# A change to a kernel

A Trainium2 kernel in raw Bass. Each change is traced through the code before it is run; then its result is given, and at the end why.

## The inputs

From the reference program:

~~~python
kernel_name = 'mk_decoder_preln_d1_seqx_r4_b41b0b'
~~~

The reference program's inputs, by name, type and shape:

~~~text
x: float32 [2, 512, 512]
ctx_2048: float32 [2, 1024, 512]
L0_attn_Wq: float32 [512, 512]
L0_attn_Wk: float32 [512, 512]
L0_attn_Wv: float32 [512, 512]
L0_attn_Wo: float32 [512, 512]
L0_attn_gamma: float32 [32]
L0_attn_beta: float32 [32]
L0_xattn_Wq: float32 [512, 512]
L0_xattn_bq: float32 [512]
L0_xattn_Wkv: float32 [512, 1024]
L0_xattn_bkv: float32 [1024]
L0_xattn_Wp: float32 [512, 512]
L0_xattn_bp: float32 [512]
L0_ffn_gate_w: float32 [8, 512]
L0_ffn_w1: float32 [8, 352, 512]
L0_ffn_w2: float32 [8, 352, 512]
L0_ffn_w3: float32 [8, 512, 352]
L0_ffn_sw1: float32 [704, 512]
L0_ffn_sw2: float32 [704, 512]
L0_ffn_sw3: float32 [512, 704]
~~~

## The kernel

This version passes the check below. Parts that the changes do not touch are left out, as marked.

~~~python
from contextlib import ExitStack
from math import log
import concourse.bass as bass
from concourse import mybir
F32 = mybir.dt.float32
F32R = mybir.dt.float32r
BF16 = mybir.dt.bfloat16
F16 = mybir.dt.float16
U8 = mybir.dt.uint8
U32 = mybir.dt.uint32
I32 = mybir.dt.int32
ALU = mybir.AluOpType
# ... lines 13 to 15 left out
P = 128
# ... lines 17 to 19 left out
H, D = 16, 32
# ... lines 21 to 24 left out
KEYS = 2 * 1024
KT = KEYS // P
# ... lines 27 to 36 left out
def constants(nc, ctx):
# ... lines 38 to 42 left out
    ident16 = sb("ident16", [P, P], F16)
# ... lines 44 to 47 left out
    with nc.Block(no_gpsimd_drain=True) as block:
        @block.gpsimd
        def _(pool):
# ... lines 51 to 61 left out
            nc.gpsimd.tensor_copy(ident16[:, :], ident[:, :]).then_inc(made, 1)
            pool.wait_ge(made, 6)
    return x_res, (ident, mask, minus_half, minus_one, ident16, ident_bf)
# ... lines 65 to 71 left out
def self_attention(nc, x_dram, w_dram, gamma_dram, beta_dram, ctxT_dram, raw0, raw0_in, wkv_dram, wkv_in, stage, x_res,
                   ident, mask, minus_half, slots_dram, mv_out):
    with ExitStack() as ctx:
# ... lines 75 to 79 left out
        def sem(name):
            made.append(ctx.enter_context(nc.semaphore("sa_" + name)))
            return made[-1]
# ... lines 83 to 146 left out
        av_ok = sem("av_ok")
# ... lines 148 to 162 left out
        ROUNDS = [slice(0, 1), slice(1, 2), slice(2, 4), slice(4, 6), slice(6, TT)]
# ... lines 164 to 170 left out
        def _(sp):
            def load_x(i, tiles):
                sp.dma_start(x_res[:, tiles, :], x_tiles[:, tiles, :]).then_inc(x_in[i], 16)
# ... lines 174 to 193 left out
            sp.wait_ge(av_ok, B * HG * BT)
# ... lines 195 to 197 left out
        def _(pool):
# ... lines 199 to 202 left out
            def power(r):
                pool.wait_ge(ve_ok, r + 1)
                tiles = ROUNDS[r]
                pool.tensor_tensor(rstd[:, tiles], ve[:, tiles], minus_half[:, tiles], ALU.pow).then_inc(rstd_ok, 1)
# ... lines 207 to 233 left out
        def _(act):
            nc.scalar.dma_start(gam[:, :], gamma_dram.partition_broadcast(P)).then_inc(gb_in, 16)
            nc.scalar.dma_start(bet[:, :], beta_dram.partition_broadcast(P)).then_inc(gb_in, 16)
            def high_weights(m, i):
# ... lines 238 to 241 left out
                nc.scalar.copy(w_hi[:, m, 2 * i:2 * i + 2, :], halves(m)[i]).then_inc(w_hi_ok, 1)
            def high_wo():
                act.wait_ge(w_in[4], 16)
                nc.scalar.copy(w_hi[:, 3, :, :], w_raw[:, 3, :, :]).then_inc(w_hi_ok, 1)
            def read_z(n):
                act.wait_ge(zT_ok, n + 1)
                nc.scalar.copy(row_halves(z_hi[:, n % 2, :, :].rearrange("p k n -> p (k n)"), CK),
                               row_halves(tb[turn_of("z", n) % 2][:, :], CK)).then_inc(zhi_ok, 1)
            def read_v(n):
                act.wait_ge(qkv_ok, 3 * n + 3)
                nc.scalar.copy(v[:, n, :], pj[(3 * n + 2) % 2][:, :]).then_inc(v_read, 1)
            def read_qkT(n):
                for i, (what, dst) in enumerate((("q", qT), ("k", kT))):
                    act.wait_ge(qkT_ok, 2 * n + i + 1)
                    nc.scalar.copy(dst[:, :, n % BT * P:(n % BT + 1) * P],
# ... lines 257 to 265 left out
            def squares(n):
                for part in range(PARTS):
                    if n:
                        act.wait_ge(av_ok, (n - 1) * BT + (BT if part == PARTS - 1 else part + 1))
# ... lines 270 to 275 left out
            nc.scalar.copy(root[:, 0, 0:2], eps[:, :])
# ... lines 277 to 321 left out
        def _(v_):
# ... lines 323 to 327 left out
            def statistics(r):
                tiles = ROUNDS[r]
                v_.wait_ge(x_in[r], 16)
                for t in range(tiles.start, tiles.stop):
                    link(nc.vector.bn_stats(stats[:, t % 2, :], x_res[:, t, :]))
                    link(nc.vector.bn_aggr(mv[:, t, :], stats[:, t % 2, :]))
                nc.vector.tensor_scalar(ve[:, tiles], mv[:, tiles, 1], LN_EPS, None, ALU.add).then_inc(ve_ok, 1)
# ... lines 335 to 375 left out
            def take_sums(n):
                v_.wait_ge(av_ok, BT * (n + 1))
# ... lines 378 to 466 left out
        def _(pe):
# ... lines 468 to 524 left out
            def values(step):
# ... lines 526 to 529 left out
                for kt in ((0,), (1,), (2, 3))[part]:
# ... lines 531 to 539 left out
                    ins.then_inc(av_ok, 1)
            def attention(b, tiles):
# ... lines 542 to 548 left out
                pe.wait_ge(v_read, tiles)
                pe.wait_ge(qk_read, 2 * tiles)
# ... lines 551 to 603 left out
def there(n, count):
    return not isinstance(n, int) or 0 <= n < count
def at_least(n, first):
    return not isinstance(n, int) or n >= first
# ... lines 608 to 610 left out
def keys_values_queries(nc, ctxT_dram, raw0, raw0_in, wkv_in, wq_dram, wq_in, wq_views, bkv_dram, bq_dram, w_hi, w_lo, k_parts,
# ... lines 612 to 614 left out
    with ExitStack() as ctx:
# ... lines 616 to 619 left out
        def sem(name):
            return ctx.enter_context(nc.semaphore("ck_" + name))
# ... lines 622 to 686 left out
        def tiles(engine, step_of):
# ... lines 688 to 715 left out
        def _(pool):
# ... lines 717 to 720 left out
            def key_rests(u, n):
                pool.wait_ge(kint_ok, n + 1)
                if at_least(n, 1):
# ... lines 724 to 726 left out
                if at_least(n, 2):
# ... lines 728 to 738 left out
            tiles(pool, step_of)
# ... lines 740 to 756 left out
        def _(act):
            def high_context(t, n, turn):
                if t % BLOCK_TILES == 0:
                    act.wait_ge(raw_in[t // BLOCK_TILES], 16 * turn + 16)
                if at_least(n, 2):
                    act.wait_ge(v_ok, n - 1)
                nc.scalar.copy(c_hi[:, t % 2, :, :], raw_tile(t)).then_inc(chi_ok, 1)
            def high_weights(m, ks):
                act.wait_ge(wkv_in[m], 16)
                nc.scalar.copy(w_hi[:, ks, m * C:(m + 1) * C], wkv_part(v_raw, m)[:, ks, :]).then_inc(whi_ok, 1)
            def keep_keys(u, n):
                act.wait_ge(tr_ok, n + 1)
                pairs = k_parts[0:3 * D, :, :].rearrange("p h (c two) -> p h two c", two=2)
                nc.scalar.copy(pairs[:, :, u, bass.ds((n - u) * (P // 2), P)], tr[u][:, :, :]).then_inc(tr_read, 1)
            def high_keys(u, n):
                act.wait_ge(kq_ok, n + 1)
                nc.scalar.copy(parts[:, u, :, 0, :], kq[:, :, :]).then_inc(hi_ok, 1)
            def middle_keys(u, n):
                act.wait_ge(rest_ok, n + 1)
                nc.scalar.copy(parts[:, u, :, 1, :], rest[:, u, :, :]).then_inc(mid_ok, 1)
            def high_z(c):
# ... lines 778 to 782 left out
                nc.scalar.copy(c_hi[:, c % 2, :, :], row_halves(vb[c % 2][:, :], CK)).then_inc(zhi_ok, 1)
            def triple(c):
                act.wait_ge(q1_ok, c + 1)
                act.wait_ge(tr_ok, KT + c - 1)
                nc.scalar.copy(parts[:, c % 2, :, :, :], q1[:, c % 2, :, :].unsqueeze(2).broadcast_to([P, H, 3, D]))\
                    .then_inc(q3_ok, 1)
            def keep_queries(c):
                act.wait_ge(tr_ok, KT + c + 1)
                nc.scalar.copy(q_int[0:3 * D, c, :, :], tr[c % 2][:, :, :]).then_inc(tr_read, 1)
            def step_of(t, n, turn):
                u = t % 2
                if not (isinstance(n, int) and n < 2):
# ... lines 795 to 800 left out
                if isinstance(n, int) and n == LOOP_TILES - 1:
                    act.wait_ge(wq_in, 16)
                    nc.scalar.copy(wq_hi[:, :, :], wq_raw[:, :, :]).then_inc(wq_hi_ok, 1)
# ... lines 804 to 808 left out
            tiles(act, step_of)
# ... lines 810 to 831 left out
        def _(v_):
# ... lines 833 to 837 left out
            def quantise_keys(u, n):
# ... lines 839 to 843 left out
                if at_least(n, 1):
# ... lines 845 to 849 left out
                if at_least(n, 2):
# ... lines 851 to 876 left out
            def step_of(t, n, turn):
# ... lines 878 to 880 left out
                turn_done = t == LOOP_TILES - 1 and not (isinstance(n, int) and n == KT - 1)
                if turn_done:
                    v_.wait_ge(vf_ok, n + 1)
                    if not isinstance(n, int):
# ... lines 885 to 887 left out
                if turn_done:
                    if isinstance(n, int):
# ... lines 890 to 893 left out
                if isinstance(n, int) and n < LOOP_TILES:
                    statistics(BT + n, 2 * n)
                elif isinstance(n, int) and n == LAST:
                    nc.vector.tensor_scalar(ve[:, :], mv[:, :, 1], LN_EPS, None, ALU.add).then_inc(ve_ok, 1)
                    nc.vector.tensor_scalar(nmean[:, :], mv[:, :, 0], -1.0, None, ALU.mult).then_inc(ve_ok, 1)
                if isinstance(n, int) and LAST <= n < LAST + 2:
# ... lines 900 to 937 left out
            tiles(v_, step_of)
# ... lines 939 to 960 left out
        def _(pe):
            def keys(u, n):
                pe.wait_ge(clo_ok, n + 1)
                if at_least(n, 2):
# ... lines 965 to 981 left out
            def values(u, n):
                if at_least(n, 2):
# ... lines 984 to 991 left out
            def turn(u, n):
                if at_least(n, 2):
                    pe.wait_ge(tr_read, n - 1)
                for h in range(H):
                    ins = nc.tensor.transpose(tr[u][:, h, :], parts[:, u, h, :, :].rearrange("p a d -> p (a d)"),
                                              ident_bf[:, :])
                ins.then_inc(tr_ok, 1)
            def turn_keys(u, n):
                pe.wait_ge(lo_ok, n + 1)
                turn(u, n)
            def turn_queries(c):
                pe.wait_ge(q3_ok, c + 1)
                turn(c % 2, KT + c)
            def turn_z(c):
                pe.wait_ge(z_ok, c + 1)
                if c < 2:
                    pe.wait_ge(vf_ok, KT - 1 + c)
                else:
                    pe.wait_ge(zlo_ok, c - 1)
                for k in range(CK):
                    ins = nc.tensor.transpose(vb[c % 2][:, k * P:(k + 1) * P], z[:, c % 2, k * P:(k + 1) * P], ident[:, :])
                ins.then_inc(zT_ok, 1)
            def queries(c):
                pe.wait_ge(zlo_ok, c + 1)
                if c < 2:
                    pe.wait_ge(kf_ok, KT - 1 + c)
                else:
                    pe.wait_ge(qf_ok, c - 1)
                pe.wait_ge(wq_lo_ok, 2)
                for k in range(CK):
                    for j, (a, w) in enumerate(((c_hi, wq_hi), (c_lo, wq_hi), (c_hi, wq_lo))):
                        ins = nc.tensor.matmul(kb[c % 2][:, :], a[:, c % 2, k, :], w[:, k, :],
                                               start=(k == 0 and j == 0), stop=(k == CK - 1 and j == 2))
                ins.then_inc(pq_ok, 1)
            def step_of(t, n, turn):
                u = t % 2
                first = isinstance(n, int) and n == 0
                if first:
                    first_keys()
                else:
                    keys(u, n)
                if isinstance(n, int) and n == KT - 1:
                    turn_z(0)
                values(u, n)
                if there(n - 2, KT):
                    turn_keys(u, n - 2)
            tiles(pe, step_of)
            turn_z(1)
            for c in range(TT):
                queries(c)
                if c + 2 < TT:
                    turn_z(c + 2)
                if c < 2:
                    turn_keys(c, KT - 2 + c)
                else:
                    turn_queries(c - 2)
            turn_queries(TT - 2)
            turn_queries(TT - 1)
FRONT = 3 * 512
BACK = KEYS - FRONT
PAIR_TILES = KEYS // (2 * P)
WORDS = KEYS // 4
def cross_scores(nc, k_parts, v_raw, v_rstep, v_int, q_int, q_step, q_nstep, o_raw, z_sum, wp_dram, bp_dram, wp, ident16,
                 p_int, pairs, pT, p_step, v_step, minus_one, x_res, used_before, ff_dram, ff_raw, ff_in):
    with ExitStack() as ctx:
        def sb(name, shape, dt):
            return ctx.enter_context(nc.sbuf_tensor(name, shape, dt))
        def psum(name, shape, dt):
            return ctx.enter_context(nc.psum_tensor(name, shape, dt))
        def sem(name):
            return ctx.enter_context(nc.semaphore("cs_" + name))
        top = sb("cs_top", [P, 2, 2], F32)
        top1 = sb("cs_top1", [P, 2], F32)
        step_now = sb("cs_step_now", [P, H], F32)
        nstep_now = sb("cs_nstep_now", [P, H], F32)
        z_now = sb("cs_z_now", [P, H, 2], F32)
        bias = sb("cs_bias", [P, 2], F32)
        table = sb("cs_table", [P, 1], F32)
        s = psum("cs_s", [P, 2 * FRONT + BACK], F32)
        s_a = [s[:, 0:FRONT], s[:, KEYS:KEYS + FRONT]]
        s_b = s[:, FRONT:KEYS]
# ... lines 1073 to 1078 stand in the diff
        ea_ok = sem("ea_ok")
        eb_ok = sem("eb_ok")
# ... lines 1081 to 1086 stand in the diff
        v_scaled = sem("v_scaled")
        v_own = sem("v_own")
        v_shifted = sem("v_shifted")
        v_done = sem("v_done")
        top_ok = sem("top_ok")
        low_heads = sem("low_heads")
        high_heads = sem("high_heads")
        sums_kept = sem("sums_kept")
        w_in = sem("w_in")
        whi_ok = sem("whi_ok")
        wlo_ok = sem("wlo_ok")
        xb_ok = sem("xb_ok")
        scaled = sem("scaled")
        block = ctx.enter_context(nc.Block(no_gpsimd_drain=True))
        UNITS = TT * H
        LAG = 3
        def units(engine, step):
            for h in range(H - 1):
                step(0, h, h)
            with engine.Fori(0, TT - 1) as t:
                step(t, H - 1, t * H + H - 1)
                for h in range(H - 1):
                    step(t + 1, h, t * H + H + h)
            step(TT - 1, H - 1, UNITS - 1)
            for n in range(UNITS, UNITS + LAG + 1):
                step(TT, n - UNITS, n)
        def exists(n):
            return not isinstance(n, int) or 0 <= n < UNITS
        w_raw, w_hi, w_lo, bias_p = wp
        HH = H // 2
        @block.sync
        def _(sp):
            sp.wait_ge(v_done, H)
            sp.dma_start(w_raw, wp_dram.rearrange("(k p) n -> p k n", p=P)).then_inc(w_in, 16)
            sp.dma_start(bias_p[:, :], bp_dram.partition_broadcast(P)).then_inc(w_in, 16)
            sp.wait_ge(wlo_ok, CK)
            for c in range(RAW):
                sp.dma_start(ff_raw[:, c, :], ff_dram[c, :, :]).then_inc(ff_in[c], 16)
        @block.gpsimd
        def _(pool):
            def steps_of(t, heads, ready):
                nc.gpsimd.tensor_copy(step_now[:, heads], q_step[:, t, heads]).then_inc(ready, 1)
                nc.gpsimd.tensor_copy(nstep_now[:, heads], q_nstep[:, t, heads]).then_inc(ready, 1)
            def sums_of(t, heads, ready):
                nc.gpsimd.tensor_copy(z_sum[:, t, heads, :], z_now[:, heads, :]).then_inc(ready, 1)
            def next_low(t):
                pool.wait_ge(ea_ok, (t - 1) * H + HH)
                steps_of(t, slice(0, HH), low_heads)
                sums_of(t - 1, slice(0, HH), low_heads)
            def next_high(t):
                pool.wait_ge(ea_ok, t * H)
                steps_of(t, slice(HH, H), high_heads)
                sums_of(t - 1, slice(HH, H), high_heads)
            def quantise_values(h):
                of_head = v_raw[:, :, h * D:(h + 1) * D]
                if h < SELF_SCALED:
                    nc.gpsimd.tensor_tensor(of_head, of_head, v_rstep[:, h * D:(h + 1) * D].unsqueeze(1).broadcast_to([P, KT, D]),
                                            ALU.mult).then_inc(v_own, 1)
                    pool.wait_ge(v_own, h + 1)
                else:
                    pool.wait_ge(v_scaled, h - SELF_SCALED + 1)
                nc.gpsimd.tensor_scalar(of_head, of_head, 1.0, MAGIC, ALU.mult, ALU.add).then_inc(v_shifted, 1)
                pool.wait_ge(v_shifted, h + 1)
                nc.gpsimd.tensor_scalar(v_int[:, :, h * D:(h + 1) * D], of_head, -MAGIC, 1.0, ALU.add, ALU.mult)\
                    .then_inc(v_done, 1)
            def unpack(n):
                keys = pairs[:, n % 2, :].bitcast(U8).rearrange("p (b q two) -> p two b q", b=PAIR_TILES, two=2)
                tiles = pT[:, n % 2, :, :].rearrange("p (b two) q -> p two b q", two=2)
# ... lines 1155 to 1161 stand in the diff
                    pool.wait_ge(w_in, 32)
                nc.gpsimd.tensor_copy(w_hi[:, k, :], w_raw[:, k, :]).then_inc(whi_ok, 1)
            def weight_rests(k):
                pool.wait_ge(whi_ok, k + 1)
                nc.gpsimd.tensor_tensor(w_lo[:, k, :], w_raw[:, k, :], w_hi[:, k, :].bitcast(F32), ALU.subtract).then_inc(wlo_ok, 1)
            def add_bias(t):
                nc.gpsimd.tensor_tensor(x_res[:, t, :], x_res[:, t, :], bias_p[:, :], ALU.add).then_inc(xb_ok, 1)
            def invert_sums(t, i):
                heads = slice(i * H // 4, (i + 1) * H // 4)
                if i == 0:
                    pool.wait_ge(low_heads, 2 + 3 * (t + 1))
                    pool.wait_ge(high_heads, 2 + 3 * (t + 1))
                    nc.gpsimd.tensor_tensor(p_step[:, t, :], z_sum[:, t, :, 0], z_sum[:, t, :, 1], ALU.add).then_inc(scaled, 1)
                    pool.wait_ge(scaled, 8 * t + 1)
                nc.gpsimd.tensor_tensor(p_step[:, t, heads], p_step[:, t, heads], minus_one[:, heads], ALU.pow).then_inc(scaled, 1)
            def scale_by_heads(t):
                pool.wait_ge(scaled, 8 * t + 5)
                nc.gpsimd.tensor_scalar(p_step[:, t, :], p_step[:, t, :], Q_FLOOR, 0.0, ALU.max, ALU.add).then_inc(scaled, 1)
                pool.wait_ge(scaled, 8 * t + 6)
                pool.wait_ge(out_read, H * (t + 1))
                heads = o_raw[:, t, :].rearrange("p (h d) -> p h d", h=H)
                nc.gpsimd.tensor_tensor(heads, heads, p_step[:, t, :].unsqueeze(2).broadcast_to([P, H, D]),
                                        ALU.mult).then_inc(scaled, 1)
            def scale_by_values(t):
                pool.wait_ge(scaled, 8 * t + 7)
                nc.gpsimd.tensor_tensor(o_raw[:, t, :], o_raw[:, t, :], v_step[:, :], ALU.mult).then_inc(scaled, 1)
            steps_of(0, slice(0, HH), low_heads)
            steps_of(0, slice(HH, H), high_heads)
            for h in range(SELF_SCALED):
                quantise_values(h)
            for n in range(UNITS):
                t, h = n // H, n % H
                if SELF_SCALED <= n + 3 < H:
                    quantise_values(n + 3)
                if t and h == 0:
                    next_high(t)
                if t and 1 <= h <= 4:
                    invert_sums(t - 1, h - 1)
                if t and h == 6:
                    scale_by_heads(t - 1)
                if t and h == 7:
                    scale_by_values(t - 1)
                if h == 9 and t + 1 < TT:
                    next_low(t + 1)
                if t in (1, 2) and 10 <= h < 14:
                    k = 2 * t - 2 + (h - 10) // 2
                    if h % 2:
                        weight_rests(k)
                    else:
                        split_weights(k)
                if t in (3, 4) and 10 <= h < 14:
                    add_bias(4 * t - 12 + h - 10)
                unpack(n)
            for s in used_before:
                nc.gpsimd.sem_clear(range(s, s + 1))
            pool.wait_ge(scaled, 8 * (TT - 1))
            pool.wait_ge(xb_ok, TT)
            pool.wait_ge(wlo_ok, CK)
            pool.wait_ge(ea_ok, UNITS)
            sums_of(TT - 1, slice(0, H), sums_kept)
            pool.wait_ge(sums_kept, 1)
        @block.scalar
        def _(act):
            def step(t, h, n):
                u = h % 2
                if exists(n):
                    if h == 0:
                        act.wait_ge(low_heads, 3 * t + 2)
                    if h == HH:
                        act.wait_ge(high_heads, 3 * t + 2)
                    act.wait_ge(bias_ok, n + 1)
                    if at_least(n, 2):
                        act.wait_ge(pairs_ok, n - 1)
                    nc.scalar.activation(p_int[:, u, FRONT:KEYS], s_b, ACT.Exp, bias=bias[:, u:u + 1],
                                         scale=step_now[:, h:h + 1], accum_out=z_now[:, h, 1:2]).then_inc(eb_ok, 1)
                    nc.scalar.activation(p_int[:, u, 0:FRONT], s_a[u], ACT.Exp, bias=bias[:, u:u + 1],
                                         scale=step_now[:, h:h + 1], accum_out=z_now[:, h, 0:1]).then_inc(ea_ok, 1)
                if at_least(n, 1) and exists(n - 1):
# ... lines 1240 to 1246 stand in the diff
        def _(v_):
            def step(t, h, n):
                u = h % 2
                if exists(n):
                    v_.wait_ge(sa_ok, n + 1)
                    nc.vector.tensor_reduce(top[:, u, 0:1], own[u], AX_X, ALU.max).then_inc(max_ok, 1)
                if at_least(n, LAG + 1) and exists(n - LAG - 1):
                    head = (h - LAG - 1) % H
                    tile = t if h > LAG else t - 1
# ... lines 1256 to 1261 stand in the diff
                    if h == HH:
                        v_.wait_ge(high_heads, 3 * t + 2)
                    v_.wait_ge(sb_ok, n + 1)
                    nc.vector.tensor_reduce(top[:, u, 1:2], shared[u], AX_X, ALU.max).then_inc(max_ok, 1)
                    v_.wait_ge(max_ok, 2 * n + 2)
                    nc.vector.tensor_reduce(top1[:, u:u + 1], top[:, u, :], AX_X, ALU.max).then_inc(top_ok, 1)
                    v_.wait_ge(top_ok, n + 1)
                    if at_least(n, 2):
                        v_.wait_ge(ea_ok, n - 1)
                    nc.vector.tensor_scalar(bias[:, u:u + 1], top1[:, u:u + 1], nstep_now[:, h:h + 1], LN_PMAX,
                                            ALU.mult, ALU.add).then_inc(bias_ok, 1)
                if isinstance(n, int) and n + SELF_SCALED < H:
                    cols = slice((n + SELF_SCALED) * D, (n + SELF_SCALED + 1) * D)
                    nc.vector.tensor_tensor(v_raw[:, :, cols], v_raw[:, :, cols],
                                            v_rstep[:, cols].unsqueeze(1).broadcast_to([P, KT, D]),
                                            ALU.mult).then_inc(v_scaled, 1)
            units(v_, step)
        @block.tensor
        def _(pe):
            def scores_a(t, h, u):
                for i, c in enumerate(((0, 1, 2), (1, 2, 0))[u]):
                    ins = nc.tensor.matmul(s_a[u][:, c * 512:(c + 1) * 512], q_int[0:3 * D, t, h, :],
                                           k_parts[0:3 * D, h, c * 512:(c + 1) * 512], start=True, stop=True)
                    if i == 1:
                        ins.then_inc(sa_ok, 1)
            def scores_b(t, h):
                nc.tensor.matmul(s_b, q_int[0:3 * D, t, h, :], k_parts[0:3 * D, h, FRONT:KEYS], start=True,
                                 stop=True).then_inc(sb_ok, 1)
            def values(t, h, n):
                head = (h - LAG) % H
                pe.wait_ge(moved, n - 1 if exists(n - 2) else UNITS)
                if not exists(n - 1):
                    pe.wait_ge(out_read, n - LAG)
# ... lines 1295 to 1301 stand in the diff
                    ins = nc.tensor.matmul(turned[:, 0:D], pT[:, (h - LAG) % 2, k, :],
                                           v_int[:, k, head * D:(head + 1) * D], start=(k == 0), stop=(k == KT - 1))
                ins.then_inc(av_ok, 1)
            def transposes(u):
                for k in range(PAIR_TILES):
# ... lines 1307 to 1312 stand in the diff
                next_t, next_h = t + (h + 1) // H, (h + 1) % H
                if at_least(n, 1) and exists(n - 1):
# ... lines 1315 to 1326 stand in the diff
                        pe.wait_ge(out_read, n - LAG + 1)
                    transposes(1 - u)
            scores_a(0, 0, 0)
            scores_b(0, 0)
            units(pe, step)
def cross_attention(nc, wq, bq, ctxT, raw0, raw0_in, wkv_in, bkv, wp, bp, v_raw, x_res, mv, rstd, ident, minus_half,
                    minus_one, ident16, ident_bf, used, ff_dram, ff_raw, ff_in):
    with ExitStack() as ctx:
        def sb(name, shape, dt):
            return ctx.enter_context(nc.sbuf_tensor(name, shape, dt))
        k_parts = sb("k_parts", [3 * D, H, KEYS], BF16)
        v_step = sb("v_step", [P, C], F32)
        with nc.sbuf_tensor("wq_raw", [P, CK, C], F32) as wq_raw:
            pass
        with nc.sbuf_tensor("wq_lo", [P, CK, C], F32R) as wq_lo, nc.sbuf_tensor("wq_hi", [P, CK, C], F32R) as wq_hi:
            pass
        v_int = sb("v_int", [P, KT, C], F16)
        with nc.sbuf_tensor("wkv_hi", [P, CK, 2 * C], F32R) as w_hi, nc.sbuf_tensor("wkv_lo", [P, CK, 2 * C], F32R) as w_lo:
            pass
        q_int = sb("q_int", [3 * D, TT, H, P], BF16)
        q_step = sb("q_step", [P, TT, H], F32)
        q_nstep = sb("q_nstep", [P, TT, H], F32)
        v_rstep = raw0[:, :, :].rearrange("p k n -> p (k n)")[:, 0:C]
        wq_in = ctx.enter_context(nc.semaphore("wq_in"))
        keys_values_queries(nc, ctxT, raw0, raw0_in, wkv_in, wq, wq_in, (wq_raw, wq_hi, wq_lo), bkv, bq, w_hi, w_lo, k_parts, v_raw, v_step,
                            v_rstep, x_res, mv, rstd, q_int, q_step, q_nstep, minus_half, ident, ident_bf)
        o_raw = v_raw[:, 0:TT, :]
        w_raw = v_raw[:, TT:TT + CK, :]
        p_int = sb("cs_p_int", [P, 2, KEYS], U8)
        pairs = sb("cs_pairs", [P, 2, WORDS], I32)
        pT = sb("cs_pT", [P, 2, KT, P], F16)
        sb("cs_gap", [P, 2 * P], F32)
        w_hi = sb("wp_hi", [P, CK, C], F32R)
        w_lo = sb("wp_lo", [P, CK, C], F32R)
        bias = sb("bias_p", [P, C], F32)
        z_sum = sb("z_sum", [P, TT, H, 2], F32)
        p_step = sb("p_step", [P, TT, H], F32)
        cross_scores(nc, k_parts, v_raw, v_rstep, v_int, q_int, q_step, q_nstep, o_raw, z_sum, wp, bp,
                     (w_raw, w_hi, w_lo, bias), ident16, p_int, pairs, pT, p_step, v_step, minus_one, x_res, used,
                     ff_dram, ff_raw, ff_in)
        return o_raw, z_sum, p_step, v_step, w_hi, w_lo
def scale_output(nc, pool, t, chain, done, o_raw, z_sum, p_step, v_step, minus_one):
    o = o_raw[:, t, :]
    heads = o.rearrange("p (h d) -> p h d", h=H)
    nc.gpsimd.tensor_tensor(p_step[:, t, :], z_sum[:, t, :, 0], z_sum[:, t, :, 1], ALU.add).then_inc(chain, 1)
    pool.wait_ge(chain, done + 1)
    nc.gpsimd.tensor_tensor(p_step[:, t, :], p_step[:, t, :], minus_one[:, :], ALU.pow).then_inc(chain, 1)
    pool.wait_ge(chain, done + 2)
    nc.gpsimd.tensor_scalar(p_step[:, t, :], p_step[:, t, :], Q_FLOOR, 0.0, ALU.max, ALU.add).then_inc(chain, 1)
    pool.wait_ge(chain, done + 3)
    nc.gpsimd.tensor_tensor(heads, heads, p_step[:, t, :].unsqueeze(2).broadcast_to([P, H, D]), ALU.mult).then_inc(chain, 1)
    pool.wait_ge(chain, done + 4)
    nc.gpsimd.tensor_tensor(o, o, v_step[:, :], ALU.mult).then_inc(chain, 1)
E_N, I_W = 8, 352
SHARED_W = 2 * I_W
SHARED = -(-SHARED_W // P)
GROUP = 2
FIRST = 2 * GROUP
RAW = 3
HALF_T = TOKENS // 2
TOP = 2
RUNS = TOKENS * TOP // P + E_N - 1
UP_W = CK * 2 * I_W
DN = -(-I_W // P)
EXPERT_W = UP_W + DN * C
LATE = 1
EARLY = 2
TAIL = SHARED_W - (SHARED - 1) * P
assert 2 * TAIL == P
LAST_RUN = [min(TOKENS // P * (e + 1), RUNS - E_N + e + 1) - 1 for e in range(E_N)]
def run_rows(dram, u):
    return dram[u * P:(u + 1) * P, :]
def output_and_experts(nc, gate_dram, rank_dram, starts_dram, w_dram, experts_dram, slots_dram, y_dram, out_dram, x_res, mv,
                       rstd, ident, mask, minus_half, minus_one, late, raw_1, w_in):
    o_raw, z_sum, p_step, v_step, wp_hi, wp_lo = late
    with ExitStack() as ctx:
        def sb(name, shape, dt):
            return ctx.enter_context(nc.sbuf_tensor(name, shape, dt))
        def psum(name, shape, dt):
            return ctx.enter_context(nc.psum_tensor(name, shape, dt))
        def sem(name):
            return ctx.enter_context(nc.semaphore("ff_" + name))
# ... lines 1409 to 1445 left out
        with ExitStack() as last_room:
            def last(name, shape, dt):
                return last_room.enter_context(nc.sbuf_tensor(name, shape, dt))
            raw_2 = last("ff_raw_2", [P, GROUP, 3 * C], F32)
            last("ff_gap_2", [P, EXPERT_W - GROUP * 3 * C], F32)
            up_hi_2 = last("ff_up_hi_2", [P, 2, 2, CK, P], F32R)
            up_lo_2 = last("ff_up_lo_2", [P, 2, 2, CK, P], F32R)
            last("ff_gap_3", [P, EXPERT_W - 8 * C], F32)
            dn_hi_2 = last("ff_dn_hi_2", [P, GROUP, C], F32R)
            dn_lo_2 = last("ff_dn_lo_2", [P, GROUP, C], F32R)
            h_hi_2 = last("ff_h_hi_2", [P, GROUP, TOKENS], F32R)
            h_lo_2 = last("ff_h_lo_2", [P, GROUP, TOKENS], F32R)
            chosen = last("ff_chosen", [P, 4, TOP, C], F32)
            act_s_2 = last("ff_s_2", [P, 2, HALF_T], F32)
            g_2 = last("ff_g_2", [P, 2, HALF_T], F32)
# ... lines 1461 to 1490 left out
        run_expert = sb("ff_run_expert", [1, RUNS], I32)
# ... lines 1492 to 1494 left out
        py = [psum(f"ff_py{i}", [P, C], F32) for i in range(2)]
# ... lines 1496 to 1604 left out
        def _(act):
            def split_up(c):
# ... lines 1607 to 1610 left out
                nc.scalar.copy(up_hi(c).rearrange("p a k n -> p (a k n)")[:, 0:width], raw(c)[:, 0:width]).then_inc(uhi_ok, 1)
            def split_down(c):
                nc.scalar.copy(dn_hi(c), raw(c)[:, 2 * C:3 * C]).then_inc(dhi_ok, 1)
            def half_hidden(c, b):
# ... lines 1615 to 1619 left out
                nc.scalar.copy(h_hi(c)[rows, b * HALF_T:(b + 1) * HALF_T], g(c)[rows, b, :]).then_inc(hhi_ok, 1)
# ... lines 1621 to 1623 left out
            def turned(u):
# ... lines 1625 to 1627 left out
                nc.scalar.copy(zgT[:, u % 2, :, :], row_halves(pc[1][:, :], CK)).then_inc(zgT_read, 1)
            def result(u):
# ... lines 1630 to 1632 left out
                nc.scalar.copy(yv[:, u % 2, :], py[u % 2][:, :]).then_inc(y_read, 1)
            def high_o(n):
# ... lines 1635 to 1637 left out
                nc.scalar.copy(o_hi[:, n % 2, :, :], row_halves(to[n % 2][:, :], CK)).then_inc(ohi_ok, 1)
            def high_z(t):
                act.wait_ge(zT_ok, t + 1)
                nc.scalar.copy(zT_hi[:, :, t * P:(t + 1) * P], row_halves(tz[t % 2][:, :], CK)).then_inc(zhi_ok, 1)
            for n in range(TT + 1):
# ... lines 1643 to 1648 left out
                if n == 2:
                    act.wait_ge(small_in, 48)
                    nc.scalar.copy(g_hi[:, :, :], g_raw[:, :, :]).then_inc(ghi_ok, 1)
# ... lines 1652 to 1656 left out
            for b in range(2):
                act.wait_ge(lgT_ok, b + 1)
                nc.scalar.copy(lgT[:, b * HALF_T:(b + 1) * HALF_T], pc[b][0:E_N, :]).then_inc(lgT_read, 1)
# ... lines 1660 to 1671 left out
            turned(0)
            for u in range(RUNS):
# ... lines 1674 to 1677 left out
                if u + 1 < RUNS:
                    turned(u + 1)
# ... lines 1680 to 1743 left out
        def _(v_):
# ... lines 1745 to 1857 left out
            def turned(u):
# ... lines 1859 to 1897 left out
            for u in range(RUNS):
# ... lines 1899 to 1904 left out
                turned(u)
# ... lines 1906 to 1924 left out
        def _(pe):
# ... lines 1926 to 2004 left out
            def down_part(c, t):
                tile = slice(t * P, (t + 1) * P)
                if rows_of(c) == P:
                    pairs = ((h_hi, dn_hi), (h_lo, dn_hi), (h_hi, dn_lo))
                else:
                    pairs = ((h_hi, dn_hi), (h_hi, dn_lo))
                for i, (hh, w) in enumerate(pairs):
# ... lines 2012 to 2106 left out
def decoder_layer(nc, x, ctxT, wq, wk, wv, wo, gamma, beta, cwq, cbq, cwkv, cbkv, cwp, cbp,
                  gate, rank, starts, weights, experts, out):
    with ExitStack() as ctx:
        x_res, (ident, mask, minus_half, minus_one, ident16, ident_bf) = constants(nc, ctx)
# ... lines 2111 to 2120 left out
        with nc.sbuf_tensor("stage", [P, KT, C], F32) as stage, \
# ... lines 2122 to 2124 left out
            late = cross_attention(nc, cwq, cbq, ctxT, raw0, raw0_in, wkv_in, cbkv, cwp, cbp, stage, x_res, mv, rstd,
                                   ident, minus_half, minus_one, ident16, ident_bf, used, weights, ff_raw, ff_in)
        output_and_experts(nc, gate, rank, starts, weights, experts, slots_dram, y_dram, out, x_res, mv, rstd, ident, mask,
                           minus_half, minus_one, late, ff_raw, ff_in)
def _arrays(inputs):
# ... lines 2130 to 2149 left out
    last = [u[SHARED - 1].reshape(P, CK, P) for u in up]
    both = np.concatenate([w[:, :, 0:TAIL] for w in last], axis=2).reshape(P, C)
# ... lines 2152 to 2174 left out
~~~

## The check

Each version is built for the chip and then run in the instruction-level simulator with its race detector on. The run must end, and the outputs must be finite and agree with the reference within bounds. A version can fail by a data race, a semaphore race, a deadlock, NaN or inf, wrong values, a read of memory that it has not written, or a refusal by the build. The simulator fills memory that was never written with NaN and refuses most reads of bytes that still belong to an earlier tile.

## Change 1, to the kernel above

~~~diff
--- before.py
+++ after.py
@@ -1073,6 +1073,7 @@
         own = [s[:, 0:1024], s[:, KEYS + 512:KEYS + FRONT]]
         shared = [s[:, 1024:KEYS], s[:, FRONT:KEYS + 512]]
         turned = psum("cs_turned", [P, 512], F32)
+        last_turned = s_a[0][:, 0:512]
         sa_ok = sem("sa_ok")
         sb_ok = sem("sb_ok")
         bias_ok = sem("bias_ok")
@@ -1081,6 +1082,7 @@
         pairs_ok = sem("pairs_ok")
         moved = sem("moved")
         pT_ok = sem("pT_ok")
+        pT_late = sem("pT_late")
         av_ok = sem("av_ok")
         out_read = sem("out_read")
         max_ok = sem("max_ok")
@@ -1155,7 +1157,7 @@
                 pool.wait_ge(moved, n + 1)
                 if n >= 2:
                     pool.wait_ge(av_ok, n - 1)
-                for r in range(2):
+                for r in range(1 if n >= UNITS - 2 else 2):
                     nc.gpsimd.tensor_copy(tiles[:, r, :, :], keys[:, r, :, :]).then_inc(pT_ok, 1)
             def split_weights(k):
                 if k == 0:
@@ -1240,7 +1242,8 @@
                     act.wait_ge(pairs_ok, n)
                     if at_least(n, 3):
                         act.wait_ge(pT_ok, 2 * n - 4)
-                    nc.scalar.copy(pairs[:, 1 - u, :], turned[:, :].bitcast(I32)).then_inc(moved, 1)
+                    source = last_turned if isinstance(n, int) and n == UNITS else turned[:, :]
+                    nc.scalar.copy(pairs[:, 1 - u, :], source.bitcast(I32)).then_inc(moved, 1)
             nc.scalar.activation(table[:, :], ident16[:, 0:1], ACT.Exp)
             units(act, step)
         @block.vector
@@ -1256,6 +1259,13 @@
                     v_.wait_ge(av_ok, n - LAG)
                     nc.vector.tensor_scalar(o_raw[:, tile, head * D:(head + 1) * D], turned[:, 0:D], 1.0, None,
                                             ALU.mult).then_inc(out_read, 1)
+                if isinstance(n, int) and n in (UNITS, UNITS + 1):
+                    last = n - 2
+                    keys = pairs[:, last % 2, :].bitcast(U8).rearrange("p (b q two) -> p two b q", b=PAIR_TILES, two=2)
+                    tiles = pT[:, last % 2, :, :].rearrange("p (b two) q -> p two b q", two=2)
+                    v_.wait_ge(moved, last + 1)
+                    v_.wait_ge(av_ok, last - 1)
+                    nc.vector.tensor_copy(tiles[:, 1, :, :], keys[:, 1, :, :]).then_inc(pT_late, 1)
                 if exists(n):
                     if h == 0:
                         v_.wait_ge(low_heads, 3 * t + 2)
@@ -1295,7 +1305,11 @@
                 if isinstance(t, int) and t == 0:
                     for _ in range(4):
                         nc.tensor.matmul(turned[:, 0:P], ident16[:, :], ident16[:, :], start=True, stop=True)
-                pe.wait_ge(pT_ok, 2 * (n - LAG) + 2)
+                if isinstance(n, int) and n - LAG >= UNITS - 2:
+                    pe.wait_ge(pT_ok, 2 * (UNITS - 2) + n - LAG - UNITS + 3)
+                    pe.wait_ge(pT_late, n - LAG - UNITS + 3)
+                else:
+                    pe.wait_ge(pT_ok, 2 * (n - LAG) + 2)
                 if isinstance(t, int) and (t == 0 or t == 1 and h < LAG) or head >= H - LAG:
                     pe.wait_ge(v_done, head + 1)
                 for k in range(KT):
@@ -1307,6 +1321,11 @@
                     ins = nc.tensor.transpose(turned[:, k * (P // 2):(k + 1) * (P // 2)].bitcast(F16),
                                               p_int[:, u, 2 * k * P:2 * (k + 1) * P].bitcast(F16), ident16[:, :])
                 ins.then_inc(pairs_ok, 1)
+            def last_transposes(u):
+                for k in range(PAIR_TILES):
+                    ins = nc.tensor.transpose(last_turned[:, k * (P // 2):(k + 1) * (P // 2)].bitcast(F16),
+                                              p_int[:, u, 2 * k * P:2 * (k + 1) * P].bitcast(F16), ident16[:, :])
+                ins.then_inc(pairs_ok, 1)
             def step(t, h, n):
                 u = h % 2
                 following = exists(n + 1)
@@ -1315,12 +1334,14 @@
                     pe.wait_ge(ea_ok, n)
                 if following:
                     scores_a(next_t, next_h, 1 - u)
+                if isinstance(n, int) and n == UNITS:
+                    last_transposes(1 - u)
                 if at_least(n, LAG) and exists(n - LAG):
                     values(t, h, n)
                 if following:
                     pe.wait_ge(eb_ok, n + 1)
                     scores_b(next_t, next_h)
-                if at_least(n, 1) and exists(n - 1):
+                if at_least(n, 1) and exists(n - 1) and not (isinstance(n, int) and n == UNITS):
                     if at_least(n, 2):
                         pe.wait_ge(moved, n - 1)
                     if at_least(n, LAG):
~~~

### Trace

1. Hunks in order.
 - `last_turned = s_a[0][:, 0:512]` names columns 0:512 of `s`, which are one 2 KiB bank.
 - A semaphore `pT_late` is added.
 - Pool `unpack(n)` makes only the r=0 copy for the last two units.
 - The scalar copy at n == UNITS reads `last_turned`.
 - Vector gains the r=1 copy at n = UNITS and UNITS+1, from `pairs` to `pT`, incrementing `pT_late`.
 - PE `values` waits on new counts for the last two units.
 - `last_transposes` is defined.
 - PE calls it at n == UNITS before `values`, and the ordinary transposes are skipped on that trip.

2. Numbers. `add_bias(4 * t - 12 + h - 10)` for t in (3, 4) covers tiles 0 to 7, and the pool waits `xb_ok` for TT, so TT = 8 and UNITS = 128. `units` ends with step(7, 15, 127), then step(8, 0, 128) to step(8, 3, 131), all with Python ints. The loop body has a non-int n (the existing isinstance tests separate the two cases), so every new branch falls outside the loop. H is even, so h % 2 equals the parity of n.

3. Bank 0. PE at n=128 has u=0. It passes `pe.wait_ge(ea_ok, n)`, so ea_ok >= 128, and then runs `last_transposes(1)`. Could anyone still use bank 0? Its last scores are unit 126 (`s_a[0]`). The scalar read of them ends with ea_ok 127. The vector read `own[0]` precedes bias_ok 127, on which that activation waited. Unit 127 uses `s_a[1]` (columns 2048:3584) and `s_b` (1536:2048). No scores for unit 128 exist. Both readers are behind ea_ok 128, so the bank is free.

4. The source of the transposes. `p_int[:, 1, :]` must hold unit 127 whole. The scalar engine issues the FRONT:KEYS part (eb_ok) and then the 0:FRONT part (ea_ok) on a strict FIFO. Completion of the second at 128 covers the first. Nothing overwrites slot 1 later.

5. Shape and legality. For k = 0..7 the output is 64 fp32 columns viewed as 128 F16, with unit step and even length, starting on a 4-byte boundary. The Trainium skill's page on PSUM says such a 2-byte transpose puts each element at its own address. The eight pieces fill 512 words. `source.bitcast(I32)` is [P, 512], matching WORDS = 2048/4. Slicing the AP again is the same form as `s_a[u][:, c * 512:...]`.

6. Waits lost with the skipped block. On the n=128 trip it held moved >= 127 and out_read >= 126, both guarding `turned`. The transposes no longer touch `turned`, but `values` does. At n=128 (unit 125) `values` waits moved >= 127, so the copy of unit 126 has left. Does it lack an out_read wait, since exists(127) is true? Unit 124's result had to be read before unit 126 was transposed over it: PE's n=127 trip waits out_read >= 125. That earlier wait still stands. At n=129 `values` waits moved >= 128 and out_read >= 126. At n=130 it waits moved >= 128 and out_read >= 127. Each overwrite of `turned` therefore follows the matching read.

7. pairs_ok. One increment per unit remains: unit 126 at PE n=127, unit 127 at PE n=128. Scalar n=128 waits pairs_ok >= 128, which only `last_transposes` can supply, so it reads bank 0 after the final transpose. PE is elsewhere then: `values` writes `turned`, which is a different bank because `s` spans 3584 columns, or seven banks.

8. Scalar destination at n=128: `pairs[:, 1, :]`. The old reader is the pool unpack of unit 125. The wait is pT_ok >= 252. Units 0 to 125 give 2 * 126 = 252 and unit 126 adds a single one. So 252 means exactly that unit 125 is complete. At n=127 the wait is 250, which covers unit 124. The shortened counts begin only after these thresholds.

9. Vector copy at n=128: last=126. It waits moved >= 127, so `pairs[:, 0, :]` is filled. It waits av_ok >= 125, so PE has finished unit 124, the former holder of pT slot 0. The pool's older write to the same half is ordered through pT_ok, PE and av_ok. At n=129: last=127, moved >= 128 and av_ok >= 126 cover slot 1. The two rearranges are those of `unpack`, and index 1 is the half that the pool omits.
 Pool writes even k tiles and vector writes odd k tiles, so their bytes are disjoint. The source reads overlap only as reads. A detector using bounding ranges would object, but nothing printed suggests that.
 U8 to F16 in SBUF is an ordinary copy for VectorE, and exact for 0..255. It has one tensor input, so the two-input quadrant hang does not arise from it.

10. PE counts. n=129: pT_ok >= 2*126 + 126 - 128 + 3 = 253 and pT_late >= 1. The pool reaches 253 after unit 126's one copy. n=130: 254 and 2, which matches pool and vector. n=128, unit 125: the else branch asks 252. Each semaphore has one incrementing engine, so no other increment can satisfy a wait. Reads use `pT[:, (h - LAG) % 2]`: h=1 gives 0 (unit 126) and h=2 gives 1 (unit 127).

11. Is there a cycle? PE n=127 needs out_read 125. Vector n=128 performs that readout before the new block, needing av_ok 125 from PE's `values` in that same trip, which comes before the transposes. Then the vector waits moved 127. The scalar gives it after pairs_ok 127 and needs nothing from the vector beyond bias_ok 128, which is already issued. PE n=128 needs ea_ok 128, moved 127 and pT_ok 252. Vector n=129 reads out unit 125 (av_ok 126), then needs moved 128, supplied by scalar from `last_transposes` and pT_ok 252. PE n=129 needs out_read 126, which the vector issues before its second copy, and pT_late 1, already given. PE n=130 needs out_read 127; vector n=130 supplies it after av_ok 127. Every edge points backwards.

12. Semaphore allocation. `pT_late` takes one more. The pool clears `used_before` for later use, and the lines making that list and the later ff semaphores are left out. Whether one extra shifts a number outside the list cannot be seen. No printed line shows a shortage of semaphores.

13. Leaving the block. Every scalar, vector and pool result at the tail is awaited by PE, except the last readouts, which are unchanged. The bank-0 read is behind moved 128, and PE waits on that.

14. Weighing. The riskiest new access is `last_transposes` writing bank 0. It is closed by `pe.wait_ge(ea_ok, n)` at n=128. The pT half written by vector is closed by `v_.wait_ge(av_ok, last - 1)` and, for the reader, by the pT_late wait. The remaining doubts are the unseen semaphore list and how finely interleaved bytes are compared. The forecast is that the version passes.

Verdict before the run: it passes the check (chance of passing: 90 in 100).

### Result

The version passed the check. It also gave the right result on a Trainium2 chip.

## Why change 1 passed

A near version deadlocked:

~~~text
DeadlockException: Deadlock detected!
simulate(): machine quiescent with 37 timeline(s) still parked — deadlock:
  core 0 I-4489: parked on SemWait { wait: SyncWait { sync_type: semaphore, id: 194, ant_name: Some("cs_moved"), wait_mode: sem_ge_imm, wait_value: Some(127), wait_reg: None }, receive_overhead_ns: 8 }
  core 0 I-4881: parked on SemWait { wait: SyncWait { sync_type: semaphore, id: 193, ant_name: Some("cs_pairs_ok"), wait_mode: sem_ge_imm, wait_value: Some(127), wait_reg: None }, receive_overhead_ns: 4 }
[cut]
~~~

From that version to this one:

~~~diff
--- before.py
+++ after.py
@@ -1083,4 +1083,5 @@
         moved = sem("moved")
         pT_ok = sem("pT_ok")
+        pT_late = sem("pT_late")
         av_ok = sem("av_ok")
         out_read = sem("out_read")
@@ -1253,4 +1254,10 @@
                     v_.wait_ge(sa_ok, n + 1)
                     nc.vector.tensor_reduce(top[:, u, 0:1], own[u], AX_X, ALU.max).then_inc(max_ok, 1)
+                if at_least(n, LAG + 1) and exists(n - LAG - 1):
+                    head = (h - LAG - 1) % H
+                    tile = t if h > LAG else t - 1
+                    v_.wait_ge(av_ok, n - LAG)
+                    nc.vector.tensor_scalar(o_raw[:, tile, head * D:(head + 1) * D], turned[:, 0:D], 1.0, None,
+                                            ALU.mult).then_inc(out_read, 1)
                 if isinstance(n, int) and n in (UNITS, UNITS + 1):
                     last = n - 2
@@ -1259,11 +1266,5 @@
                     v_.wait_ge(moved, last + 1)
                     v_.wait_ge(av_ok, last - 1)
-                    nc.vector.tensor_copy(tiles[:, 1, :, :], keys[:, 1, :, :]).then_inc(pT_ok, 1)
-                if at_least(n, LAG + 1) and exists(n - LAG - 1):
-                    head = (h - LAG - 1) % H
-                    tile = t if h > LAG else t - 1
-                    v_.wait_ge(av_ok, n - LAG)
-                    nc.vector.tensor_scalar(o_raw[:, tile, head * D:(head + 1) * D], turned[:, 0:D], 1.0, None,
-                                            ALU.mult).then_inc(out_read, 1)
+                    nc.vector.tensor_copy(tiles[:, 1, :, :], keys[:, 1, :, :]).then_inc(pT_late, 1)
                 if exists(n):
                     if h == 0:
@@ -1305,5 +1306,9 @@
                     for _ in range(4):
                         nc.tensor.matmul(turned[:, 0:P], ident16[:, :], ident16[:, :], start=True, stop=True)
-                pe.wait_ge(pT_ok, 2 * (n - LAG) + 2)
+                if isinstance(n, int) and n - LAG >= UNITS - 2:
+                    pe.wait_ge(pT_ok, 2 * (UNITS - 2) + n - LAG - UNITS + 3)
+                    pe.wait_ge(pT_late, n - LAG - UNITS + 3)
+                else:
+                    pe.wait_ge(pT_ok, 2 * (n - LAG) + 2)
                 if isinstance(t, int) and (t == 0 or t == 1 and h < LAG) or head >= H - LAG:
                     pe.wait_ge(v_done, head + 1)
~~~

The easiest break is on the vector queue at n = 128. The added copy waits `v_.wait_ge(moved, last + 1)`, that is moved >= 127. The scalar engine gives that after pairs_ok 127, which comes from PE's transposes on trip 127. These wait `pe.wait_ge(out_read, n - LAG + 1)`, which is 125. Increment 125 is the vector's own readout of unit 124, also at n = 128. Here that readout stands before the copy and needs only `v_.wait_ge(av_ok, n - LAG)`, 125, which PE's `values` gives earlier on trip 127.

The near version put the copy first. Its message shows waits on `cs_moved` for 127 and `cs_pairs_ok` for 127: the second is likely the scalar link of the ring. PE's wait on out_read 125 is inferred from the code, since the printed list is cut. The rule comes from the code: the readout sits behind the blocked wait on one vector stream.

The near version also let vector increment `pT_ok` beside the pool. `pT_late` keeps the two counts apart. No run shown tests that part alone (not run).

The trace in hindsight. The forecast was right. Step 11 decided it: it puts the readout that gives out_read 125 before the wait for moved 127, the order that the near version lacked. Step 10 rightly closes the shared-count risk with one incrementing engine per semaphore.

Step 13 is false: "Every scalar, vector and pool result at the tail is awaited by PE". The pool itself waits for `scaled`, 8 * (TT - 1) = 56, `xb_ok`, `wlo_ok` and `sums_kept`; PE waits for none of these. The verdict does not depend on it.

Step 12 rested on left-out lines, and step 9 left open how finely bytes are compared. The pass settles both doubts for the check, and the chip run gave the right result.

To carry over. When work is added to an in-order engine stream during a pipeline's drain, follow its new wait back through the other engines, and check that no link needs an increment issued later on that same stream.
